# A change to a kernel

A Trainium2 kernel in Tile for eight cores. Each change is traced through the code before it is run; then its result is given, and at the end why.

## The inputs

From the reference program:

~~~python
kernel_name = 'mk_early_fusion_d1_tok_img768_r4_15b259'
~~~

The reference program's inputs, by name, type and shape, before any split over the cores:

~~~text
x: bfloat16 [32, 224, 224, 3]
txt: bfloat16 [32, 77, 192]
L0_tok_W: bfloat16 [192, 768]
L0_tok_b: bfloat16 [192]
L0_tok_cls_token: bfloat16 [1, 1, 192]
L0_tok_pos_embed: bfloat16 [1, 197, 192]
L0_attn_Wq: bfloat16 [192, 192]
L0_attn_bq: bfloat16 [192]
L0_attn_Wk: bfloat16 [192, 192]
L0_attn_bk: bfloat16 [192]
L0_attn_Wv: bfloat16 [192, 192]
L0_attn_bv: bfloat16 [192]
L0_attn_Wo: bfloat16 [192, 192]
L0_attn_bo: bfloat16 [192]
L0_ffn_Wsc: bfloat16 [192, 4]
L0_ffn_bsc: bfloat16 [4]
L0_ffn_W1c: bfloat16 [4, 192, 768]
L0_ffn_b1c: bfloat16 [4, 768]
L0_ffn_W2c: bfloat16 [4, 768, 192]
L0_ffn_b2c: bfloat16 [4, 192]
L0_ffn_Wsu: bfloat16 [192, 4]
L0_ffn_bsu: bfloat16 [4]
L0_ffn_W1u: bfloat16 [4, 192, 768]
L0_ffn_b1u: bfloat16 [4, 768]
L0_ffn_W2u: bfloat16 [4, 768, 192]
L0_ffn_b2u: bfloat16 [4, 192]
~~~

## The kernel

This version passes the check below.

~~~python
import numpy as np
import ml_dtypes
import concourse.bass as bass
from concourse import mybir
F32 = mybir.dt.float32
BF = mybir.dt.bfloat16
U16 = mybir.dt.uint16
I32 = mybir.dt.int32
ALU = mybir.AluOpType
ACTF = mybir.ActivationFunctionType
AX = mybir.AxisListType
NB = 4
S = 274
NT = NB * S
TT = 9
TW = TT * 128
D = 192
F = 768
CAP = 2192
NS = 1536
def input_shard_spec():
    return {
        "x": (("core_a", "core_b", "hbm"), None, None, None),
        "txt": (("core_a", "core_b", "hbm"), None, None),
    }
def _tables():
    bf = ml_dtypes.bfloat16
    r = np.arange(128)
    h4, half, j = r // 32, (r % 32) // 16, r % 16
    cs = np.zeros((128, 3, S), np.float32)
    s = np.arange(S, dtype=np.float32)
    for g in range(3):
        d = 64 * g + 16 * h4 + j
        inv = (1.0 / (np.float32(10000.0) ** ((d // 2).astype(np.float32) * 2.0 / D))).astype(np.float32)
        ang = s[None, :] * inv[:, None]
        sgn = np.where(d % 2 == 0, -1.0, 1.0)[:, None]
        cs[:, g, :] = np.where(half[:, None] == 0, np.cos(ang), sgn * np.sin(ang))
    ident = np.eye(128, dtype=np.float32)
    dup = ((r[:, None] // 32 == r[None, :] // 32) & (r[:, None] % 16 == r[None, :] % 16)).astype(np.float32)
    ind = np.zeros((2, TW), np.float32)
    for b in range(NB):
        ind[1, S * b] = 1.0
        ind[0, S * b + 1 : S * b + 197] = 1.0
    valid = np.zeros((128, TT), np.float32)
    tt = np.arange(TT)[None, :]
    valid[:] = ((tt // 3) * 384 + 3 * r[:, None] + tt % 3 < NT).astype(np.float32)
    tb = np.zeros((128, 264), np.float32)
    tb[:, 0:128] = r[:, None] < r[None, :]
    tb[:, 128:256] = r[:, None] % 16 == r[None, :] % 16
    tb[:, 256:264] = r[:, None] // 16 == np.arange(8)[None, :]
    tf = np.zeros((128, 192), np.float32)
    tf[:, 0:96] = 16 * np.arange(96)
    tf[:, 96:112] = np.arange(16) - 7.5
    tf[:, 112:121] = 128 * np.arange(9) - 2
    tf[:, 121:133] = np.arange(12)
    tf[:, 133] = r
    tf[:, 134] = r - 64
    tf[:, 136:154] = np.repeat(128 * (np.arange(9) - 9), 2)
    tf[:, 154:163] = (1 - valid) * 1536 - 7.5
    tf[:, 163:172] = valid
    return (
        cs.astype(bf),
        np.concatenate([ident, dup], 1).astype(bf),
        ind.astype(bf),
        tb.astype(bf),
        tf,
    )
def kernel(tc, ins, outs):
    nc = tc.nc
    out = outs[0]
    I = {k: v[tuple(slice(None) for _ in v.shape)] for k, v in ins.items()}
    cs_np, id_np, ind_np, tb_np, tf_np = _tables()
    cs_d = nc.inline_tensor(cs_np, name="cs_tab")
    id_d = nc.inline_tensor(id_np, name="id_tab")
    ind_d = nc.inline_tensor(ind_np, name="ind_tab")
    tb_d = nc.inline_tensor(tb_np, name="tb_tab")
    tf_d = nc.inline_tensor(tf_np, name="tf_tab")
    with tc.sbuf_pool(name="const", bufs=1) as cp, tc.sbuf_pool(name="work", bufs=3) as wp, tc.psum_pool(
        name="ps", bufs=1
    ) as pp:
        def cols(t):
            return slice(384 * (t // 3) + t % 3, 384 * (t // 3) + 384, 3)
        rot = [["m1"], 0]
        def m1(shape, dt=F32):
            rot[1] += 1
            tag = rot[0][rot[1] % len(rot[0])]
            return pp.tile(shape, dt, tag=tag, bufs=2 if tag == "m1" else 1, name="m1")
        WIDE, NARROW = ["m1", "O", "m1", "L"], ["m1"]
        def s2(shape, dt=F32):
            return pp.tile(shape, dt, tag="s2", bufs=2, name="s2")
        def ol(nm):
            return pp.tile([128, S], F32, tag=nm, bufs=1, name=nm)
        xr = cp.tile([112, 8, 672], BF, name="xr", tag="tB", bufs=1)
        xv = I["x"].rearrange("b (h e i) w c -> (b h e) i (w c)", e=2, i=8)
        idd = cp.tile([128, 256], BF, name="idd")
        ident, dup = idd[:, 0:128], idd[:, 128:256]
        wt = cp.tile([128, 2, F], BF, name="wt")
        wqk = cp.tile([128, 2, 2, D], BF, name="wqk")
        wv = cp.tile([128, 2, D], BF, name="wv")
        cs = cp.tile([128, 3, S], BF, name="cs")
        hb = nc.dram_tensor("hb_scratch", [NT, D], BF)
        hbv = hb[:, :].rearrange("(b s) d -> b s d", b=NB)
        add = cp.tile([128, TT, D], BF, name="add", tag="tG", bufs=1)
        ind = cp.tile([128, TW], BF, name="ind", tag="tH", bufs=1)
        bc = cp.tile([128, D], BF, name="bc")
        wos = cp.tile([128, 3, D], BF, name="wos")
        for q in range(2):
            nc.sync.dma_start(out=xr[:, :, 336 * q : 336 * q + 336], in_=xv[:, :, 336 * q : 336 * q + 336])
        nc.scalar.dma_start(out=idd[:], in_=id_d[:, :])
        nc.scalar.dma_start(out=wt[:, 0, :], in_=I["L0_tok_W"][0:128, :])
        nc.scalar.dma_start(out=wt[0:64, 1, :], in_=I["L0_tok_W"][128:192, :])
        for qk, nm in enumerate("qk"):
            w = I["L0_attn_W" + nm]
            nc.scalar.dma_start(out=wqk[:, 0, qk, :], in_=w[0:128, :])
            nc.sync.dma_start(out=wqk[0:64, 1, qk, :], in_=w[128:192, :])
            nc.sync.dma_start(
                out=wqk[64:65, 1, qk, :], in_=I["L0_attn_b" + nm].rearrange("(o d) -> o d", o=1)
            )
        dm = cp.tile([128, 8], F32, name="dm")
        nc.vector.memset(dm[:], 0.0)
        nc.scalar.preload_act_table_set("natural_log_exp_and_others")
        nc.vector.memset(ind[:], 0.0)
        nc.vector.memset(bc[:], 0.0)
        nc.vector.memset(add[96:128, 6:9, :], 0.0)
        nc.sync.dma_start(out=ind[0:2, :], in_=ind_d[:, :])
        nc.sync.dma_start(out=bc[0:1, :], in_=I["L0_tok_b"].rearrange("(o d) -> o d", o=1))
        nc.sync.dma_start(out=bc[1:2, :], in_=I["L0_tok_cls_token"][0, :, :])
        nc.scalar.dma_start(out=wv[:, 0, :], in_=I["L0_attn_Wv"][0:128, :])
        nc.sync.dma_start(out=wv[0:64, 1, :], in_=I["L0_attn_Wv"][128:192, :])
        nc.sync.dma_start(out=wv[64:65, 1, :], in_=I["L0_attn_bv"].rearrange("(o d) -> o d", o=1))
        nc.sync.dma_start(out=cs[:], in_=cs_d[:, :, :])
        XT = cp.tile([128, 6, TW], BF, name="XT", tag="tA", bufs=1)
        nc.gpsimd.memset(XT[:, :, NT:TW], 0.0)
        XTb = XT[:, :, 0:NT].rearrange("p s (b f) -> p s b f", b=NB)
        nc.gpsimd.memset(XTb[:, :, :, 197:S], 0.0)
        nc.gpsimd.memset(XTb[:, :, :, 0:1], 0.0)
        mhalf = cp.tile([128, 1], F32, name="mhalf")
        nc.gpsimd.memset(mhalf[:], -0.5)
        rk = cp.tile([128, 3, NB, 384], BF, name="rk", tag="tE", bufs=1)
        vt = cp.tile([128, NB, 3, 208], BF, name="vt", tag="tD", bufs=1)
        nc.vector.memset(vt[:, :, 2, :], 0.0)
        nc.vector.memset(vt[:, :, :, 192:208], 1.0)
        on32 = cp.tile([128, 32], BF, name="on32")
        nc.vector.memset(on32[:], 1.0)
        aT = cp.tile([128, 3, TW], BF, name="aT")
        nc.vector.memset(aT[:, :, NT:TW], 0.0)
        nc.vector.memset(wos[:], 0.0)
        for h4 in range(4):
            nc.sync.dma_start(
                out=wos[32 * h4 : 32 * h4 + 16, :, :],
                in_=I["L0_attn_Wo"].rearrange("(g h j) d -> h j g d", g=3, h=4)[h4],
            )
        nc.sync.dma_start(out=wos[112:113, 2, :], in_=I["L0_attn_bo"].rearrange("(o d) -> o d", o=1))
        NR = 3
        nrs = []
        for i in range(NR):
            n_ = cp.tile([128, 256], BF, name=f"nr{i}")
            nc.vector.memset(n_[:, 192:256], 0.0)
            nc.vector.memset(n_[:, 192:193], 1.0)
            nrs.append(n_)
        wz = cp.tile([128, 512], BF, name="wz")
        nc.vector.memset(wz[:], 0.0)
        rot[0] = WIDE
        for i in range(12):
            wps = m1([128, 512])
            nc.tensor.matmul(wps[:], lhsT=wz[:, 0:128], rhs=wz[:], start=True, stop=True)
        xq = cp.tile([112, 14, 3, 8, 16], BF, name="xq", tag="tC", bufs=1)
        xrv = xr[:].rearrange("p i (w t u) -> p t w i u", t=3, u=16)
        for hf in range(2):
            for th in range(3):
                (nc.gpsimd if th == 2 else nc.vector).tensor_copy(
                    out=xq[:, 7 * hf : 7 * hf + 7, th], in_=xrv[:, th, 7 * hf : 7 * hf + 7]
                )
        nc.gpsimd.dma_start(out=hbv[:, 0:197, :], in_=I["L0_tok_pos_embed"][0:1, :, :].broadcast_to([NB, 197, D]))
        nc.gpsimd.dma_start(out=hbv[:, 197:S, :], in_=I["txt"])
        nc.gpsimd.memset(rk[:, :, :, S:384], 0.0)
        nc.sync.dma_start(
            out=add[:, 0:6, :].rearrange("p (c i) d -> p c (i d)", c=2),
            in_=hb[0:768, :].rearrange("(c p i) d -> p c (i d)", c=2, i=3),
        )
        nc.sync.dma_start(
            out=add[0:109, 6:9, :].rearrange("p i d -> p (i d)"),
            in_=hb[768:1095, :].rearrange("(p i) d -> p (i d)", i=3),
        )
        nc.sync.dma_start(out=add[109:110, 6, :], in_=hb[1095:1096, :])
        wtp = cp.tile([128, 2, 16, 48], BF, name="wtp")
        wtq = cp.tile([128, 2, 3, 16, 16], BF, name="wtq")
        for k, P in ((0, 128), (1, 64)):
            for c in range(3):
                nc.vector.tensor_copy(
                    out=wtp[0:P, k].rearrange("p i (j c) -> p i j c", c=3)[:, :, :, c],
                    in_=wt[0:P, k, 256 * c : 256 * c + 256].rearrange("p (i j) -> p i j", i=16),
                )
            nc.scalar.copy(out=wtq[0:P, k], in_=wtp[0:P, k].rearrange("p i (t u) -> p t i u", t=3))
        ws = cp.tile([128, 6, D], BF, name="ws")
        for th in range(3):
            ps = m1([128, 2, D], BF)
            for e in range(2):
                for k, P in ((0, 128), (1, 64)):
                    nc.tensor.transpose(
                        ps[:, e, 128 * k : 128 * k + P],
                        wtq[0:P, k, th, 8 * e : 8 * e + 8, :].rearrange("p i u -> p (i u)"),
                        ident[0:P, 0:P],
                    )
            nc.scalar.copy(out=ws[:, 2 * th : 2 * th + 2, :], in_=ps[:])
        for hf in range(2):
            for th in range(3):
                ps = s2([128, 7, 112], BF)
                for w in range(7):
                    nc.tensor.transpose(
                        ps[:, w, :], xq[:, 7 * hf + w, th].rearrange("p i u -> p (i u)"), ident[0:112, 0:112]
                    )
                pv = ps[:].rearrange("p w (b h e) -> p e b h w", b=NB, e=2)
                for e in range(2):
                    dst = (
                        XT[:, 2 * th + e, 0:NT]
                        .rearrange("p (b f) -> p b f", b=NB)[:, :, 1:197]
                        .rearrange("p b (h w) -> p b h w", w=14)[:, :, :, 7 * hf : 7 * hf + 7]
                    )
                    if e:
                        nc.scalar.copy(out=dst, in_=pv[:, e])
                    else:
                        nc.vector.tensor_copy(out=dst, in_=pv[:, e])
        sqk = cp.tile([128, 2, 2, 12, 2, 16], BF, name="sqk")
        for kk, P in ((0, 128), (1, 65)):
            sv = wqk[0:P, kk].rearrange("p q (h j) -> p q h j", j=16)
            nc.vector.tensor_copy(out=sqk[0:P, kk, :, :, 0, :], in_=sv)
            for qk in range(2):
                sp_ = wqk[0:P, kk, qk].rearrange("p (h i two) -> p h i two", h=12, two=2)
                op_ = sqk[0:P, kk, qk, :, 1, :].rearrange("p h (i two) -> p h i two", two=2)
                nc.vector.tensor_copy(out=op_[:, :, :, 0], in_=sp_[:, :, :, 1])
                nc.vector.tensor_copy(out=op_[:, :, :, 1], in_=sp_[:, :, :, 0])
        h = cp.tile([128, TT, D], F32, name="h")
        hnT = cp.tile([128, 2, TW], BF, name="hnT")
        qf = cp.tile([128, 3, NT], BF, name="qf", tag="tF", bufs=1)
        lnc = [0]
        def stats(t):
            st_ = wp.tile([128, 6], F32, name="st")
            nc.vector.bn_stats(out=st_[:], in_=h[:, t, :])
            mv = wp.tile([128, 2], F32, name="mv", bufs=4)
            nc.vector.bn_aggr(out=mv[:], in_=st_[:])
            rs = wp.tile([128, 1], F32, name="rs", bufs=4)
            nc.gpsimd.tensor_scalar_add(rs[:], mv[:, 1:2], 1e-5)
            nc.gpsimd.tensor_tensor(out=rs[:], in0=rs[:], in1=mhalf[:], op=ALU.pow)
            return mv, rs
        def norm(t, mvrs, dst):
            mv, rs = mvrs
            nr = nrs[lnc[0] % NR]
            lnc[0] += 1
            nc.vector.tensor_scalar(
                out=nr[:, 0:D], in0=h[:, t, :], scalar1=mv[:, 0:1], scalar2=rs[:], op0=ALU.subtract, op1=ALU.mult
            )
            ps = m1([128, 2, 128], BF)
            nc.tensor.transpose(ps[:, 0, :], nr[:, 0:128], ident)
            nc.tensor.transpose(ps[:, 1, :], nr[:, 128:256], ident)
            nc.scalar.copy(out=dst, in_=ps[:])
        held = {}
        def frontA(t):
            z = m1([128, D])
            for s in range(6):
                nc.tensor.matmul(
                    z[:], lhsT=XT[:, s, cols(t)], rhs=ws[:, s, :], start=(s == 0), stop=False
                )
            nc.tensor.matmul(z[:], lhsT=ind[:, cols(t)], rhs=bc[:], start=False, stop=True)
            nc.vector.tensor_tensor(out=h[:, t, :], in0=z[:], in1=add[:, t, :], op=ALU.add)
            held[t] = stats(t)
        def frontB(t):
            norm(t, held.pop(t), hnT[:, :, cols(t)])
        def proj(b, g, qk):
            ps = m1([128, S])
            for kk, P in ((0, 128), (1, 65)):
                nc.tensor.matmul(
                    ps[:],
                    lhsT=sqk[0:P, kk, qk, 4 * g : 4 * g + 4].rearrange("p h f j -> p (h f j)"),
                    rhs=hnT[0:P, kk, S * b : S * b + S],
                    start=(kk == 0),
                    stop=(kk == 1),
                )
            return ps
        def qproj(b, g):
            ps = proj(b, g, 0)
            nc.vector.tensor_tensor(out=qf[:, g, S * b : S * b + S], in0=ps[:], in1=cs[:, g, :], op=ALU.mult)
        def kproj(b, g):
            ps = proj(b, g, 1)
            kf = wp.tile([128, S], BF, name="kf")
            nc.vector.tensor_tensor(out=kf[:], in0=ps[:], in1=cs[:, g, :], op=ALU.mult)
            held["k", b, g] = kf
        def kdup(b, g):
            ps2 = m1([128, S])
            nc.tensor.matmul(ps2[:], lhsT=dup, rhs=held.pop(("k", b, g))[:], start=True, stop=True)
            nc.scalar.copy(out=rk[:, g, b, 0:S], in_=ps2[:])
        def vproj(b, kt):
            m = min(128, S - 128 * kt)
            ps = m1([128, D])
            for kk, P in ((0, 128), (1, 65)):
                nc.tensor.matmul(
                    ps[0:m, :],
                    lhsT=hnT[0:P, kk, S * b + 128 * kt : S * b + 128 * kt + m],
                    rhs=wv[0:P, kk, :],
                    start=(kk == 0),
                    stop=(kk == 1),
                )
            nc.vector.tensor_copy(out=vt[0:m, b, kt, 0:192], in_=ps[0:m, :])
        OFF = (0, 274, 420)
        pts = {}
        OL = {}
        def score(b, g, hp):
            c0 = S * b
            sp = s2([128, 2, 512])
            for kt in range(3):
                for hh in range(2):
                    r0 = 32 * (2 * hp + hh)
                    n = S - 128 * kt
                    nc.tensor.matmul(
                        sp[:, hh, OFF[kt] : OFF[kt] + n],
                        lhsT=rk[r0 : r0 + 32, g, b, 128 * kt : 128 * kt + 128],
                        rhs=qf[r0 : r0 + 32, g, c0 + 128 * kt : c0 + S],
                        start=True,
                        stop=True,
                        skip_group_check=True,
                    )
            pt = wp.tile([128, 2, 548], BF, name="pt", bufs=4)
            nc.scalar.activation(out=pt[:, :, 0:438], in_=sp[:, :, 0:438], func=ACTF.Exp, scale=0.25)
            pm = pt[:].rearrange("p h (k c) -> p h k c", c=274)[:, :, :, 0:128]
            nc.gpsimd.affine_select(
                out=pm, in_=pm, pattern=[[0, 2], [0, 2], [1, 128]], compare_op=ALU.is_ge, fill=0.0, base=0,
                channel_multiplier=-1,
            )
            pm2 = pt[:, :, 420:438]
            nc.gpsimd.affine_select(
                out=pm2, in_=pm2, pattern=[[0, 2], [1, 18]], compare_op=ALU.is_ge, fill=0.0, base=0,
                channel_multiplier=-1,
            )
            pts[b, g, hp] = pt
        def av(b, g, hp):
            if hp == 0:
                OL[b, g] = (ol("O"), ol("L"))
            O, L = OL[b, g]
            pt = pts.pop((b, g, hp))
            for dst in (O, L):
                for kt in range(3):
                    for hh in range(2):
                        h4 = 2 * hp + hh
                        n = S - 128 * kt
                        c = 16 * (4 * g + h4)
                        nc.tensor.matmul(
                            dst[32 * h4 : 32 * h4 + 32, 128 * kt : S],
                            lhsT=vt[:, b, kt, c : c + 32] if dst is O else on32[:],
                            rhs=pt[:, hh, OFF[kt] : OFF[kt] + n],
                            start=(kt == 0),
                            stop=(kt == 2),
                            skip_group_check=True,
                        )
            if hp == 1:
                del OL[b, g]
                rl = wp.tile([128, S], F32, name="rl")
                nc.scalar.activation(out=rl[:], in_=L[:], func=ACTF.Ln)
                nc.scalar.activation(out=rl[:], in_=rl[:], func=ACTF.Exp, scale=-1.0)
                nc.vector.tensor_tensor(out=aT[:, g, S * b : S * b + S], in0=O[:], in1=rl[:], op=ALU.mult)
        w1a = cp.tile([128, 8, F], BF, name="w1a")
        w1b = cp.tile([65, 8, F], BF, name="w1b")
        w2 = cp.tile([128, 8, 6, D], BF, name="w2")
        b2 = cp.tile([128, 2, D], BF, name="b2")
        wr0 = cp.tile([128, 8], BF, name="wr0")
        wr1 = cp.tile([65, 8], BF, name="wr1")
        tf = cp.tile([128, 192], F32, name="tf")
        tb = cp.tile([128, 264], BF, name="tb")
        on128 = cp.tile([128, 128], BF, name="on128")
        gT = cp.tile([128, 2, TW + 8], BF, name="gT")
        st = cp.tile([128, 2, 4], F32, name="stt")
        lg = cp.tile([128, TT, 2, 4], F32, name="lg")
        tri, msel, m8 = tb[:, 0:128], tb[:, 128:256], tb[:, 256:264]
        hi96, lo16, k9, i12 = tf[:, 0:96], tf[:, 96:112], tf[:, 112:121], tf[:, 121:133]
        pcol, pm64, tcon, inval, valid = tf[:, 133:134], tf[:, 134:135], tf[:, 136:154], tf[:, 154:163], tf[:, 163:172]
        def load_ffn():
            nc.sync.dma_start(out=tf[:], in_=tf_d[:, :])
            nc.sync.dma_start(out=tb[:], in_=tb_d[:, :])
            for ci, c in enumerate("cu"):
                e0 = 4 * ci
                nm = "L0_ffn_Ws" + c
                nc.sync.dma_start(out=wr0[:, e0 : e0 + 4], in_=I[nm][0:128, :])
                nc.sync.dma_start(out=wr1[0:64, e0 : e0 + 4], in_=I[nm][128:192, :])
                nc.sync.dma_start(out=wr1[64:65, e0 : e0 + 4], in_=I["L0_ffn_bs" + c].rearrange("(o e) -> o e", o=1))
                W1 = I["L0_ffn_W1" + c]
                nc.sync.dma_start(out=w1a[:, e0 : e0 + 4, :], in_=W1[:, 0:128, :].rearrange("e k f -> k e f"))
                nc.sync.dma_start(out=w1b[0:64, e0 : e0 + 4, :], in_=W1[:, 128:192, :].rearrange("e k f -> k e f"))
                nc.sync.dma_start(
                    out=w1b[64:65, e0 : e0 + 4, :], in_=I["L0_ffn_b1" + c].rearrange("(o e) f -> o e f", o=1)
                )
                for e in range(4):
                    nc.sync.dma_start(
                        out=w2[:, e0 + e, :, :], in_=I["L0_ffn_W2" + c][e].rearrange("(m p) d -> p m d", p=128)
                    )
                nc.sync.dma_start(out=b2[64:68, ci, :], in_=I["L0_ffn_b2" + c])
        def ffn_consts():
            nc.gpsimd.memset(b2[0:64], 0.0)
            nc.gpsimd.tensor_copy(
                out=b2[0:64, :, 128:192], in_=ident[0:64, 0:64].unsqueeze(1).broadcast_to([64, 2, 64])
            )
            nc.gpsimd.memset(on128[:], 1.0)
            nc.gpsimd.memset(gT[64:128, 1, TW : TW + 2], 1.0)
            nc.gpsimd.memset(gT[:, 0, TW : TW + 2], 0.0)
            nc.gpsimd.memset(gT[0:64, 1, TW : TW + 2], 0.0)
            nc.gpsimd.memset(st[:], 0.0)
        def woA(t):
            z = m1([128, D])
            for g in range(3):
                nc.tensor.matmul(
                    z[:], lhsT=aT[:, g, cols(t)], rhs=wos[:, g, :], start=(g == 0), stop=(g == 2)
                )
            nc.vector.tensor_tensor(out=h[:, t, :], in0=z[:], in1=h[:, t, :], op=ALU.add)
            held["w", t] = stats(t)
        def woB(t):
            norm(t, held.pop(("w", t)), gT[:, :, 128 * t : 128 * t + 128])
        def woC(t):
            ps = m1([128, 8])
            nc.tensor.matmul(ps[:], lhsT=gT[:, 0, 128 * t : 128 * t + 128], rhs=wr0[:], start=True, stop=False)
            nc.tensor.matmul(ps[:], lhsT=gT[0:65, 1, 128 * t : 128 * t + 128], rhs=wr1[:], start=False, stop=True)
            nc.vector.tensor_copy(out=lg[:, t].rearrange("p c e -> p (c e)"), in_=ps[:])
        P = lambda f, *a: (lambda: f(*a))
        def qkv(b):
            return (
                [P(kproj, b, 0), P(qproj, b, 0), P(kdup, b, 0), P(kproj, b, 1), P(qproj, b, 1), P(kdup, b, 1)]
                + [P(kproj, b, 2), P(qproj, b, 2), P(kdup, b, 2)]
                + [P(vproj, b, kt) for kt in range(3)]
            )
        frontA(0)
        frontA(1)
        frontB(0)
        frontA(2)
        frontB(1)
        frontB(2)
        for f in qkv(0):
            f()
        load_ffn()
        ffn_consts()
        nop = [lambda: None]
        def wo3(a, b, c):
            return [P(woA, a), P(woA, b), P(woB, a), P(woA, c), P(woB, b), P(woC, a), P(woB, c), P(woC, b), P(woC, c)]
        def fr3(a, b, c):
            return [P(frontA, a), P(frontA, b), P(frontB, a), P(frontA, c), P(frontB, b), P(frontB, c)]
        fills = [
            fr3(3, 4, 5) + qkv(1),
            fr3(6, 7, 8) + qkv(2),
            nop * 6 + qkv(3)[:6] + wo3(0, 1, 2)[:3] + qkv(3)[6:] + wo3(0, 1, 2)[3:],
            nop * 4 + wo3(3, 4, 5),
        ]
        rot[0] = NARROW
        units = [(b, g, hp) for b in range(NB) for g in range(3) for hp in range(2)]
        LAG = 2
        for k in range(len(units) + LAG):
            if k < len(units):
                score(*units[k])
                fl = fills[units[k][0]]
                i = k % 6
                n = len(fl)
                lo_, hi_ = n * i // 6, n * (i + 1) // 6
                for f in fl[lo_:hi_]:
                    f()
            if k >= LAG:
                av(*units[k - LAG])
        rot[0] = WIDE
        for f in wo3(6, 7, 8):
            f()
        YT = [cp.tile([128, 2, NS + 16], BF, name=f"YT{l}", tag=("tD", "tE")[l], bufs=1) for l in range(2)]
        for l in range(2):
            nc.gpsimd.memset(YT[l][:, :, NS : NS + 16], 0.0)
        mx = cp.tile([128, TT, 2], F32, name="mx")
        nc.vector.tensor_reduce(out=mx[:], in_=lg[:], axis=AX.X, op=ALU.max)
        df = cp.tile([128, TT, 4], F32, name="df")
        nc.vector.tensor_tensor(
            out=df[:], in0=lg[:, :, 0, :], in1=mx[:, :, 0:1].broadcast_to([128, TT, 4]), op=ALU.subtract
        )
        nc.scalar.activation(out=df[:], in_=df[:], func=ACTF.Exp)
        mxb = mx[:].unsqueeze(3).broadcast_to([128, TT, 2, 4])
        eq = cp.tile([128, TT, 2, 4], F32, name="eq")
        nc.vector.tensor_tensor(out=eq[:], in0=lg[:], in1=mxb, op=ALU.is_equal)
        oh = cp.tile([128, TT, 2, 4], BF, name="oh")
        cm = cp.tile([128, TT, 2], F32, name="cm")
        nc.vector.tensor_copy(out=oh[:, :, :, 0], in_=eq[:, :, :, 0])
        nc.vector.tensor_tensor(out=oh[:, :, :, 1], in0=eq[:, :, :, 1], in1=eq[:, :, :, 0], op=ALU.is_gt)
        nc.vector.tensor_tensor(out=cm[:], in0=eq[:, :, :, 1], in1=eq[:, :, :, 0], op=ALU.max)
        nc.vector.tensor_tensor(out=oh[:, :, :, 2], in0=eq[:, :, :, 2], in1=cm[:], op=ALU.is_gt)
        nc.vector.tensor_tensor(out=cm[:], in0=cm[:], in1=eq[:, :, :, 2], op=ALU.max)
        nc.vector.tensor_tensor(out=oh[:, :, :, 3], in0=eq[:, :, :, 3], in1=cm[:], op=ALU.is_gt)
        oh8 = oh[:].rearrange("p t c e -> p t (c e)")
        oh72 = oh[:].rearrange("p t c e -> p (t c e)")
        nc.vector.tensor_tensor(out=oh8, in0=oh8, in1=valid.unsqueeze(2).broadcast_to([128, TT, 8]), op=ALU.mult)
        pc = cp.tile([128, TT], F32, name="pc")
        nc.vector.tensor_reduce(out=pc[:], in_=df[:], axis=AX.X, op=ALU.add)
        nc.vector.reciprocal(out=pc[:], in_=pc[:])
        v4 = cp.tile([128, 4, TT], F32, name="v4")
        ohc = oh[:, :, 0, :].rearrange("p t e -> p e t")
        nc.vector.tensor_tensor(
            out=v4[:], in0=ohc, in1=pc[:].unsqueeze(1).broadcast_to([128, 4, TT]), op=ALU.mult
        )
        every = cp.tile([128, 8, 36], F32, name="every")
        ev = cp.tile([128, 4, 72], F32, name="ev")
        hs = [cp.tile([128, 2, NS], BF, name=f"hs{l}", tag=("tB", "tC")[l], bufs=1) for l in range(2)]
        idx = [cp.tile([128, 96], U16, name=f"idx{l}") for l in range(2)]
        idt = cp.tile([128, TT, 2, 8], U16, name="idt")
        eji = cp.tile([128, 24], I32, name="eji")
        with tc.collective(replica_groups=[list(range(8))], shared_outs=[every[:]], sems=1) as cc:
            (recv,) = cc.sems
            cc.remote_dma_broadcast_einops(
                every[:], v4[:].rearrange("p e t -> p (e t)"), remote_sem=recv, repeat="R p f -> S p R f"
            )
            tot = cp.tile([128, 8], BF, name="tot")
            with nc.allow_low_precision(reason="counts up to 9 are exact in bf16"):
                nc.vector.tensor_reduce(out=tot[:], in_=oh72.rearrange("p (t x) -> p x t", x=8), axis=AX.X, op=ALU.add)
            pr = m1([128, 80])
            nc.tensor.matmul(pr[:, 0:72], lhsT=tri, rhs=oh72, start=True, stop=False, skip_group_check=True)
            for j in range(1, TT):
                nc.tensor.matmul(
                    pr[:, 8 * j : 72], lhsT=on128[:], rhs=oh72[:, 0 : 72 - 8 * j], start=False, stop=(j == TT - 1),
                    skip_group_check=True,
                )
            nc.tensor.matmul(pr[:, 72:80], lhsT=on128[:], rhs=tot[:], start=True, stop=True, skip_group_check=True)
            kc = cp.tile([128, 8, 9], BF, name="kc")
            nc.vector.tensor_tensor(
                out=kc[:], in0=pr[:, 72:80].unsqueeze(2).broadcast_to([128, 8, 9]),
                in1=k9.unsqueeze(1).broadcast_to([128, 8, 9]), op=ALU.is_gt,
            )
            nb = cp.tile([128, 2, 4], F32, name="nb")
            nc.vector.tensor_reduce(out=nb[:].rearrange("p l e -> p (l e)"), in_=kc[:], axis=AX.X, op=ALU.add)
            nc.vector.tensor_copy(out=st[:, :, 1:4], in_=nb[:, :, 0:3])
            nc.vector.tensor_tensor(out=st[:, :, 2:4], in0=st[:, :, 2:4], in1=nb[:, :, 0:2], op=ALU.add)
            nc.vector.tensor_tensor(out=st[:, :, 3:4], in0=st[:, :, 3:4], in1=nb[:, :, 0:1], op=ALU.add)
            t1 = cp.tile([128, TT, 8], F32, name="t1")
            nc.vector.scalar_tensor_tensor(
                out=t1[:], in0=st[:].rearrange("p l e -> p (l e)").unsqueeze(1).broadcast_to([128, TT, 8]),
                scalar=128.0, in1=pr[:, 0:72].rearrange("p (t x) -> p t x", x=8), op0=ALU.mult, op1=ALU.add,
            )
            nc.vector.tensor_tensor(out=t1[:], in0=t1[:], in1=oh8, op=ALU.mult)
            sl = cp.tile([128, TT, 2], F32, name="sl")
            nc.vector.tensor_reduce(
                out=sl[:], in_=t1[:].rearrange("p t (l e) -> p t l e", l=2), axis=AX.X, op=ALU.add
            )
            nc.vector.tensor_tensor(
                out=sl[:], in0=sl[:], in1=inval.unsqueeze(2).broadcast_to([128, TT, 2]), op=ALU.add
            )
            hi = cp.tile([128, TT, 2], F32, name="hi")
            RND = 1.5 * 2.0**27
            nc.vector.tensor_scalar(out=hi[:], in0=sl[:], scalar1=RND, scalar2=RND, op0=ALU.add, op1=ALU.subtract)
            lo = cp.tile([128, TT, 2], F32, name="lo")
            nc.vector.tensor_tensor(out=lo[:], in0=sl[:], in1=hi[:], op=ALU.subtract)
            lo18 = lo[:].rearrange("p t l -> p (t l)")
            A = cp.tile([128, 18, 16], BF, name="A")
            nc.vector.tensor_tensor(
                out=A[:], in0=lo18.unsqueeze(2).broadcast_to([128, 18, 16]),
                in1=lo16.unsqueeze(1).broadcast_to([128, 18, 16]), op=ALU.is_equal,
            )
            AA = cp.tile([128, 18, 2, 16], BF, name="AA")
            nc.vector.tensor_scalar_mul(AA[:, :, 0, :], A[:], pcol)
            nc.vector.tensor_tensor(
                out=AA[:, :, 1, :], in0=A[:], in1=tcon.unsqueeze(2).broadcast_to([128, 18, 16]), op=ALU.mult
            )
            B = [cp.tile([128, TT, 96], BF, name=f"B{l}") for l in range(2)]
            cj = cp.tile([128, 2, 12, 3], F32, name="cj")
            ejf = cp.tile([128, 2, 12], F32, name="ejf")
            for l in range(2):
                nc.vector.tensor_tensor(
                    out=B[l][:], in0=hi[:, :, l : l + 1].broadcast_to([128, TT, 96]),
                    in1=hi96.unsqueeze(1).broadcast_to([128, TT, 96]), op=ALU.is_equal,
                )
                ps = m1([128, 96])
                for t in range(TT):
                    nc.tensor.matmul(
                        ps[0:32, :], lhsT=AA[:, 2 * t + l].rearrange("p a b -> p (a b)"), rhs=B[l][:, t, :],
                        start=(t == 0), stop=(t == TT - 1),
                    )
                lim = wp.tile([32, 96], BF, name="lim")
                nc.vector.tensor_copy(out=lim[:], in_=ps[0:32, :])
                ps = m1([128, 96])
                nc.tensor.matmul(ps[:], lhsT=msel[0:32, :], rhs=lim[:], start=True, stop=True)
                nc.vector.tensor_scalar(
                    out=idx[l][:], in0=ps[:], scalar1=float(TW), scalar2=None, op0=ALU.add
                )
                for q in range(2):
                    for k in range(2):
                        nc.gpsimd.indirect_copy(
                            hs[l][:, k, 768 * q : 768 * q + 768], gT[:, k, 0 : TW + 2], idx[l][:, 48 * q : 48 * q + 48],
                            i_know_this_is_slow=True,
                        )
                if l == 0:
                    nc.vector.tensor_tensor(
                        out=cj[:], in0=i12.unsqueeze(1).unsqueeze(3).broadcast_to([128, 2, 12, 3]),
                        in1=st[:, :, 1:4].unsqueeze(2).broadcast_to([128, 2, 12, 3]), op=ALU.is_ge,
                    )
                    nc.vector.tensor_reduce(out=ejf[:], in_=cj[:], axis=AX.X, op=ALU.add)
                    nc.vector.tensor_copy(out=eji[:, 0:12], in_=ejf[:, 0, :])
                    nc.vector.tensor_scalar_add(eji[:, 12:24], ejf[:, 1, :], 4.0)
            for l in range(2):
                nc.gpsimd.tensor_scalar(
                    out=YT[l][64:128, 1, 0:NS].rearrange("p (j s) -> p j s", s=128),
                    in0=ejf[64:128, l, :].unsqueeze(2).broadcast_to([64, 12, 128]),
                    scalar1=pm64[64:128], scalar2=None, op0=ALU.is_equal,
                )
            RL = cp.tile([128, 2, 18, 8], BF, name="RL")
            m8b = m8.unsqueeze(1).broadcast_to([128, 18, 8])
            nc.vector.tensor_tensor(
                out=RL[:, 0], in0=lo18.unsqueeze(2).broadcast_to([128, 18, 8]), in1=m8b, op=ALU.mult
            )
            nc.vector.tensor_tensor(
                out=RL[:, 1], in0=hi[:].rearrange("p t l -> p (t l)").unsqueeze(2).broadcast_to([128, 18, 8]),
                in1=m8b, op=ALU.mult,
            )
            ps = m1([128, 144])
            for k in range(2):
                nc.tensor.matmul(
                    ps[:], lhsT=msel, rhs=RL[:, k].rearrange("p a b -> p (a b)"), start=(k == 0), stop=(k == 1)
                )
            nc.vector.tensor_scalar(
                out=idt[:].rearrange("p t l s -> p (t l s)"), in0=ps[:], scalar1=7.5, scalar2=None,
                op0=ALU.add,
            )
            cc.wait_inc(recv, 16, acquire=[every[:]])
        nc.vector.tensor_copy(
            out=ev[:].rearrange("p e (r t) -> p e r t", r=8),
            in_=every[:].rearrange("p r (e t) -> p e r t", e=4),
        )
        cand = cp.tile([128, 4], F32, name="cand")
        nc.vector.memset(cand[:], 0.5)
        NIT = 24
        def bisect(it):
            w = 2.0 ** (-it - 1)
            cmp_ = wp.tile([128, 4, 72], BF, name="cmp_")
            nc.vector.tensor_tensor(
                out=cmp_[:], in0=ev[:], in1=cand[:].unsqueeze(2).broadcast_to([128, 4, 72]), op=ALU.is_ge
            )
            cnt = wp.tile([128, 4], BF, name="cnt")
            with nc.allow_low_precision(reason="counts up to 72 are exact in bf16"):
                nc.vector.tensor_reduce(out=cnt[:], in_=cmp_[:], axis=AX.X, op=ALU.add)
            ps = m1([128, 4])
            nc.tensor.matmul(ps[:], lhsT=on128[:], rhs=cnt[:], start=True, stop=True)
            stp = wp.tile([128, 4], F32, name="stp")
            nc.vector.tensor_scalar(
                out=stp[:], in0=ps[:], scalar1=float(CAP), scalar2=w, op0=ALU.is_ge, op1=ALU.mult
            )
            nc.vector.scalar_tensor_tensor(
                out=cand[:], in0=stp[:], scalar=(-w / 2 if it + 1 < NIT else -w), in1=cand[:], op0=ALU.add, op1=ALU.add
            )
        _, ev_regs = nc.values_load_multi_w_load_instructions(
            eji[0:1, 0:24], engines=[mybir.EngineType.PE], min_val=0, max_val=7,
            skip_runtime_bounds_check_because="a sum of at most three comparisons plus 4 for the second list",
        )
        G = [cp.tile([128, 2, TW], BF, name=f"G{l}", tag=("tG", "tH")[l], bufs=1) for l in range(2)]
        tmp = cp.tile([128, TT, D], F32, name="tmp", tag="tF", bufs=1)
        ga_ = {}
        def stage1(j):
            l, jj = divmod(j, 12)
            p1 = s2([128, 2, 512])
            pf = p1[:].rearrange("p a b -> p (a b)")
            v = ev_regs[j]
            x0 = hs[l][:, 0, 128 * jj : 128 * jj + 128]
            x1 = hs[l][0:65, 1, 128 * jj : 128 * jj + 128]
            for m in range(6):
                o = pf[:, 128 * m : 128 * m + 128]
                nc.tensor.matmul(
                    o, lhsT=w1a[:, bass.ds(v, 1), 128 * m : 128 * m + 128].rearrange("p a b -> p (a b)"), rhs=x0,
                    start=True, stop=False, skip_group_check=True,
                )
                nc.tensor.matmul(
                    o, lhsT=w1b[:, bass.ds(v, 1), 128 * m : 128 * m + 128].rearrange("p a b -> p (a b)"), rhs=x1,
                    start=False, stop=True, skip_group_check=True,
                )
            ga = wp.tile([128, 6, 128], BF, name="ga")
            nc.scalar.activation(out=ga[:].rearrange("p a b -> p (a b)"), in_=pf[:, 0:768], func=ACTF.Gelu)
            ga_[j] = ga
        yb_ = {}
        def stage2(j):
            ga = ga_.pop(j)
            Y = m1([128, D])
            for m in range(6):
                nc.tensor.matmul(
                    Y[:], lhsT=ga[:, m, :], rhs=w2[:, bass.ds(ev_regs[j], 1), m, :].rearrange("p a b -> p (a b)"),
                    start=(m == 0), stop=(m == 5),
                )
            yb = wp.tile([128, D], BF, name="yb")
            nc.scalar.copy(out=yb[:], in_=Y[:])
            yb_[j] = yb
        def stage3(j):
            l, jj = divmod(j, 12)
            yb = yb_.pop(j)
            pt_ = m1([128, 2, 128], BF)
            nc.tensor.transpose(pt_[:, 0, :], yb[:, 0:128], ident)
            nc.tensor.transpose(pt_[0:64, 1, :], yb[:, 128:192], ident)
            nc.vector.tensor_copy(out=YT[l][:, 0, 128 * jj : 128 * jj + 128], in_=pt_[:, 0, :])
            nc.vector.tensor_copy(out=YT[l][0:64, 1, 128 * jj : 128 * jj + 128], in_=pt_[0:64, 1, :])
            if jj == 11:
                for q in range(2):
                    for k in range(2):
                        nc.gpsimd.indirect_copy(
                            G[l][:, k, 576 * q : 576 * q + 576], YT[l][:, k, :], idq[l][:, 36 * q : 36 * q + 36],
                            i_know_this_is_slow=True,
                        )
        idq = []
        for l in range(2):
            q_ = cp.tile([128, 72], U16, name=f"idq{l}")
            nc.vector.tensor_copy(out=q_[:].rearrange("p (t s) -> p t s", s=8), in_=idt[:, :, l, :])
            idq.append(q_)
        def back(l, t):
            z = m1([128, D])
            nc.tensor.matmul(
                z[:], lhsT=G[l][0:68, 1, 128 * t : 128 * t + 128], rhs=b2[0:68, l, :], start=True, stop=False,
                skip_group_check=True,
            )
            nc.tensor.matmul(
                z[:, 0:128], lhsT=G[l][:, 0, 128 * t : 128 * t + 128], rhs=ident, start=False, stop=True,
                skip_group_check=True,
            )
            return z
        for j in range(26):
            if j < 24:
                stage1(j)
            if 1 <= j < 25:
                stage2(j - 1)
            if j >= 2:
                stage3(j - 2)
            if j < NIT:
                bisect(j)
            if 16 <= j < 25:
                z = back(0, j - 16)
                nc.vector.tensor_tensor(out=tmp[:, j - 16, :], in0=z[:], in1=h[:, j - 16, :], op=ALU.add)
        dl = cp.tile([128, 4, TT], F32, name="dl")
        nc.vector.tensor_tensor(
            out=dl[:], in0=v4[:], in1=cand[:].unsqueeze(2).broadcast_to([128, 4, TT]), op=ALU.is_lt
        )
        nc.vector.tensor_tensor(out=dl[:], in0=dl[:], in1=ohc, op=ALU.mult)
        dr = cp.tile([128, TT], F32, name="dr")
        nc.vector.tensor_reduce(out=dr[:], in_=dl[:].rearrange("p e t -> p t e"), axis=AX.X, op=ALU.add)
        mine = cp.tile([128, TT, D], BF, name="mine")
        gath = cp.tile([128, 8, TT, D], BF, name="gath", tag="tA", bufs=1)
        for t in range(TT):
            z = back(1, t)
            nc.vector.scalar_tensor_tensor(
                out=mine[:, t, :], in0=z[:], scalar=dr[:, t : t + 1], in1=tmp[:, t, :], op0=ALU.mult, op1=ALU.add
            )
        ov = out[:, :, :].rearrange("b s d -> (b s) d").rearrange("(r n) d -> n r d", r=8)
        with tc.collective(replica_groups=[list(range(8))], shared_outs=[gath[:]], sems=3) as cc:
            for q in range(3):
                cc.remote_dma_broadcast_einops(
                    gath[:, :, 3 * q : 3 * q + 3, :], mine[:, 3 * q : 3 * q + 3, :], remote_sem=cc.sems[q],
                    repeat="R p t f -> S p R t f",
                )
            for q in range(3):
                cc.wait_inc(cc.sems[q], 16, acquire=[gath[:, :, 3 * q : 3 * q + 3, :]])
                n = (128, 128, 109)[q]
                half = n // 2
                for i, (p0, p1) in enumerate(((0, half), (half, n))):
                    (nc.sync, nc.scalar)[i].dma_start(
                        out=ov[384 * q + 3 * p0 : 384 * q + 3 * p1].rearrange("(p i) r d -> p r (i d)", i=3),
                        in_=gath[p0:p1, :, 3 * q : 3 * q + 3, :].rearrange("p r t d -> p r (t d)"),
                    )
            nc.sync.dma_start(out=ov[1095:1096], in_=gath[109:110, :, 6, :])
~~~

## The check

Each version is built for the chip and then run in the instruction-level simulator with its race detector on. The run must end, and the outputs must be finite and agree with the reference within bounds. A version can fail by a data race, a semaphore race, a deadlock, NaN or inf, wrong values, a read of memory that it has not written, or a refusal by the build. The simulator fills memory that was never written with NaN and refuses most reads of bytes that still belong to an earlier tile. Tile gives a tile its slot at its first write; tiles of one tag take their slots in the order in which the code first writes them, while other ready work may be reordered; a deadlock over slots is found when the kernel is built. The race detector takes semaphore waits and drains, with what follows from them, as order. Queue order serves between TensorE's matmuls and transposes, except in the row-tile case below; on another engine it does not order a compute instruction's write after an earlier compute instruction's read, whatever the distance. It also counts as data races, when nothing orders them, two engines on one PSUM bank and 32-partition quadrant, reads included; two matmuls from different row tiles of one tiling mode into one bank and quadrant; and two Pool instructions in which different Q7 cores both read or both write the same 16 partitions, the cores being counted from each operand's start partition. A wait on an engine's compute instruction covers its earlier compute instructions. Most reads of SBUF or PSUM bytes last written under another tensor's name are refused, padding included.

## Change 1, to the kernel above

~~~diff
--- before.py
+++ after.py
@@ -303,7 +303,6 @@
             nc.vector.tensor_copy(out=vt[0:m, b, kt, 0:192], in_=ps[0:m, :])
         OFF = (0, 274, 420)
         pts = {}
-        OL = {}
         def score(b, g, hp):
             c0 = S * b
             sp = s2([128, 2, 512])
@@ -332,31 +331,26 @@
                 channel_multiplier=-1,
             )
             pts[b, g, hp] = pt
-        def av(b, g, hp):
-            if hp == 0:
-                OL[b, g] = (ol("O"), ol("L"))
-            O, L = OL[b, g]
-            pt = pts.pop((b, g, hp))
-            for dst in (O, L):
+        def av(b, g):
+            O, L = ol("O"), ol("L")
+            pt = [pts.pop((b, g, hp)) for hp in range(2)]
+            for dst in (L, O):
                 for kt in range(3):
-                    for hh in range(2):
-                        h4 = 2 * hp + hh
+                    for h4 in range(4):
                         n = S - 128 * kt
                         c = 16 * (4 * g + h4)
                         nc.tensor.matmul(
                             dst[32 * h4 : 32 * h4 + 32, 128 * kt : S],
                             lhsT=vt[:, b, kt, c : c + 32] if dst is O else on32[:],
-                            rhs=pt[:, hh, OFF[kt] : OFF[kt] + n],
+                            rhs=pt[h4 // 2][:, h4 % 2, OFF[kt] : OFF[kt] + n],
                             start=(kt == 0),
                             stop=(kt == 2),
                             skip_group_check=True,
                         )
-            if hp == 1:
-                del OL[b, g]
-                rl = wp.tile([128, S], F32, name="rl")
-                nc.scalar.activation(out=rl[:], in_=L[:], func=ACTF.Ln)
-                nc.scalar.activation(out=rl[:], in_=rl[:], func=ACTF.Exp, scale=-1.0)
-                nc.vector.tensor_tensor(out=aT[:, g, S * b : S * b + S], in0=O[:], in1=rl[:], op=ALU.mult)
+            rl = wp.tile([128, S], F32, name="rl")
+            nc.scalar.activation(out=rl[:], in_=L[:], func=ACTF.Ln)
+            nc.scalar.activation(out=rl[:], in_=rl[:], func=ACTF.Exp, scale=-1.0)
+            nc.vector.tensor_tensor(out=aT[:, g, S * b : S * b + S], in0=O[:], in1=rl[:], op=ALU.mult)
         w1a = cp.tile([128, 8, F], BF, name="w1a")
         w1b = cp.tile([65, 8, F], BF, name="w1b")
         w2 = cp.tile([128, 8, 6, D], BF, name="w2")
@@ -424,14 +418,6 @@
                 + [P(kproj, b, 2), P(qproj, b, 2), P(kdup, b, 2)]
                 + [P(vproj, b, kt) for kt in range(3)]
             )
-        frontA(0)
-        frontA(1)
-        frontB(0)
-        frontA(2)
-        frontB(1)
-        frontB(2)
-        for f in qkv(0):
-            f()
         load_ffn()
         ffn_consts()
         nop = [lambda: None]
@@ -439,26 +425,32 @@
             return [P(woA, a), P(woA, b), P(woB, a), P(woA, c), P(woB, b), P(woC, a), P(woB, c), P(woC, b), P(woC, c)]
         def fr3(a, b, c):
             return [P(frontA, a), P(frontA, b), P(frontB, a), P(frontA, c), P(frontB, b), P(frontB, c)]
+        def mix(a, b):
+            o = []
+            n = max(len(a), len(b))
+            for i in range(n):
+                o += a[len(a) * i // n : len(a) * (i + 1) // n] + b[len(b) * i // n : len(b) * (i + 1) // n]
+            return o
+        for f in fr3(0, 1, 2) + mix(qkv(0), fr3(3, 4, 5)):
+            f()
         fills = [
-            fr3(3, 4, 5) + qkv(1),
-            fr3(6, 7, 8) + qkv(2),
-            nop * 6 + qkv(3)[:6] + wo3(0, 1, 2)[:3] + qkv(3)[6:] + wo3(0, 1, 2)[3:],
+            mix(qkv(1), fr3(6, 7, 8)),
+            qkv(2),
+            qkv(3)[:6] + wo3(0, 1, 2)[:3] + qkv(3)[6:] + wo3(0, 1, 2)[3:],
             nop * 4 + wo3(3, 4, 5),
         ]
         rot[0] = NARROW
         units = [(b, g, hp) for b in range(NB) for g in range(3) for hp in range(2)]
-        LAG = 2
-        for k in range(len(units) + LAG):
+        for k in range(len(units) + 2):
             if k < len(units):
                 score(*units[k])
                 fl = fills[units[k][0]]
                 i = k % 6
                 n = len(fl)
-                lo_, hi_ = n * i // 6, n * (i + 1) // 6
-                for f in fl[lo_:hi_]:
+                for f in fl[n * i // 6 : n * (i + 1) // 6]:
                     f()
-            if k >= LAG:
-                av(*units[k - LAG])
+            if k >= 3 and k % 2:
+                av(*units[k - 2][:2])
         rot[0] = WIDE
         for f in wo3(6, 7, 8):
             f()
~~~

### Trace

1. The hunks in order.
 - `OL = {}` is dropped.
 - `av(b, g, hp)` becomes `av(b, g)`: it takes both `pt` tiles, runs L before O and loops over four heads. It touches PSUM tags O and L, the `pt` slots (bufs=4) and `aT`.
 - The prologue of fronts 0..2 and `qkv(0)` is removed from before `load_ffn()` and reappears after it.
 - `mix` is new. The prologue becomes `fr3(0, 1, 2) + mix(qkv(0), fr3(3, 4, 5))`.
 - `fills` is rebuilt: entry 0 is a mix, entry 1 is `qkv(2)` alone, and entry 2 loses `nop * 6`.
 - The loop calls `av` at odd k from 3, after the fills of that k.

2. Heads in `av`. For h4 = 0..3 the operand is `pt[h4 // 2][:, h4 % 2, ...]`, so heads 0,1 come from hp=0 and heads 2,3 from hp=1, which matches `h4 = 2 * hp + hh`. Each matmul writes `dst[32 * h4 : 32 * h4 + 32, 128 * kt : S]`. Could one head's `start` clear another's partial sum? The Trainium skill's PSUM page gives the zero region as the bank times the quadrants written. Every head has its own quadrant, and each starts once at kt=0 with the full width 0:274, so kt=1 and kt=2 add. All contractions use 128 rows, so there is one row tile. O and L are separate tiles. This closes.

3. `pt` slots. Scores at k=0..3 fill four slots. At k=3, `units[1][:2]` is (0,0), and `pts.pop` takes (0,0,0) and (0,0,1). At k=4 `score` needs the slot of pt 0, whose readers were already issued at k=3. At k=5 pts 2,3,4,5 are live, and `av(0,1)` follows. The last trip, k=25, gives `units[23][:2]` = (3,2). The odd k from 3 to 25 make twelve calls for twelve (b,g) pairs. No slot cycle and no missing pair.

4. Prologue. After `fr3(0, 1, 2)`, `hnT` columns 0..383 are written, and `qkv(0)` reads 0..273. In `mix` with lengths 12 and 6, n=12: each trip gives one qkv item, and each odd trip also gives one front item. `frontA(3)`, `frontA(4)`, `frontB(3)` and the rest keep their order. At most two `mv`/`rs` pairs are held, within bufs=4. Between `kproj` and its `kdup` one `kf` is held, within bufs=3. The `m1` results are each read by the function that makes them. This closes.

5. Moving `load_ffn()` and `ffn_consts()` earlier. `b2[0:64]` is set by memset and `b2[64:68]` by DMA, so their partitions are disjoint. `ident` was loaded long before. None of the tiles there shares a tag with a tile still in use. Only issue position changes.

6. Fills 0 and 1. `qkv(1)` reads `hnT` 274..547, covered by fronts 0..5 in the prologue. Fronts 6..8 end in fill 0 by k=5. `qkv(2)` reads 548..821 in k=6..11, and `qkv(3)` reads 822..1095 in k=12..16; both are covered. Scores of batch 1 begin at k=6, after fill 0 ends at i=5, and batch 2's at k=12, after fill 1. This closes.

7. Fill 2 is `qkv(3)[:6] + wo3(0, 1, 2)[:3] + qkv(3)[6:] + wo3(0, 1, 2)[3:]`. The length is 12 + 9 = 21. Indices 0..5 are qkv items and index 6 is `woA(0)`. The slices at `n * i // 6` are: k=12 (i=0) 0..2; k=13 (i=1) 3..6, since 21*2//6 = 7; k=14 (i=2) 7..9. So `woA(0)` is issued at k=13.

8. What does `woA(0)` read? `lhsT=aT[:, g, cols(0)]` for g=0,1,2, with `cols(0)` = slice(0, 384, 3), i.e. columns 0,3,...,381. Columns 276..381 lie in batch 1 (274..547). Have all three g of batch 1 been written by then?
 - `av(1,0)` comes when units[7] is reached, at k=9.
 - `av(1,1)` comes for units[9], at k=11.
 - `av(1,2)` comes for units[11], at k=13.
 Within k=13 the order is `score`, then `for f in fl[...]`, then `if k >= 3 and k % 2: av(...)`. So `woA(0)` comes before `av(1,2)`.

9. Could other writes cover `aT[:, 2, 276:382]`? The only other write to `aT` is `nc.vector.memset(aT[:, :, NT:TW], 0.0)`, columns 1096..1151. `av(0,2)` at k=7 writes 0..273 only. So the g=2 matmul of `woA(0)` reads 36 columns that nothing has written. Dependencies follow the code's order, so the later write in `av(1,2)` waits for this read rather than the read for it. The fault is the same on every schedule. In the old code 27 items put `woA(0)` at index 12, run at k=14, after the batch-1 output at k=13; the removed `nop * 6` carried that distance.

10. Which symptom? `aT` has its own untagged slot, so the bytes are not another tensor's; they are simply never written and hold the NaN fill. The access is a read of memory that the program has not written. If not stopped there, NaN would pass through z into `h[:, 0, :]` and on to the output.

11. Fill 3: `nop * 4 + wo3(3, 4, 5)` has 13 items; i=2 takes 4..5, so `woA(3)` comes at k=20. It reads columns 384..767, batches 1 and 2, and `av(2,2)` is at k=19. This closes. `wo3(6, 7, 8)` follows the last `av` at k=25.

12. Weighing: the head merge, `pt` slots and fronts hold. The certain fault is the early `woA(0)` at k=13, reading the g=2 part of batch 1 before `av(1,2)` writes it. The forecast is a failure by reading never-written SBUF, with NaN as its alternative appearance.

Verdict before the run: it reads memory that it has not written, or goes out of bounds (chance of passing: 3 in 100).

### Result

The version read memory that it had not written, or went out of bounds.

~~~text
concourse.bass_interp.WorkerFailure: Worker process crashed during simulation: 1 (exit code 1), 2 (exit code 1), 3 (exit code 1), 4 (exit code 1), 5 (exit code 1), 6 (exit code 1), 7 (exit code 1), 8 (exit code 1)
Worker 1 raised RuntimeError: Attempt to read data for sbuf tensor aT_149 (id: 22) accessed memory that's partially uninitialized
(The other workers' errors are in this exception's `raised`, and on stderr.)
~~~

## Trying a fix

Steps 7 to 9 found it: the message's tensor `aT_149` is `aT`, whose g=2 columns from 276 are read by `woA(0)` before `av(1,2)`. The repair must move `woA(0)` from k=13 to k=14. Splitting `qkv(3)` at 7 does so without padding; fill 3 already keeps its distance.

~~~diff
--- before.py
+++ after.py
@@ -437,5 +437,5 @@
             mix(qkv(1), fr3(6, 7, 8)),
             qkv(2),
-            qkv(3)[:6] + wo3(0, 1, 2)[:3] + qkv(3)[6:] + wo3(0, 1, 2)[3:],
+            qkv(3)[:7] + wo3(0, 1, 2)[:3] + qkv(3)[7:] + wo3(0, 1, 2)[3:],
             nop * 4 + wo3(3, 4, 5),
         ]
~~~

The list keeps 21 items, so k=13 takes indices 3 to 6 and `woA(0)` at index 7 falls to k=14, after `av(1,2)`. One `kf` is now held across three `wo3` items, which use no `kf` slot. `qkv(3)` still ends at index 14, run at k=16, before batch 3 scores at k=18. The remaining risk is a race that the first fault hid, from the earlier FFN loads or the merged heads. Chance of passing: 88 in 100.

The patched version passed the check.

The run confirms that one index of delay is enough: `woA(0)` at k=14 reads written columns, and the merged heads and earlier FFN loads bring no second failure under the check. The patched version was not run on a chip. The patch cures the order itself. It gives up only the issue of `woA(0)` in the trip k=13; the merged `av` and the reordered prologue stay. The "must" in the try is too strong: calling `av` before the fills within each trip would also put `av(1,2)` ahead of `woA(0)` (not run). The printed code shows no other read of `aT` ahead of its write.

## Why change 1 failed

The rule comes from the check: a version can fail by a read of memory that it has not written. A producer placed later in the code cannot supply the read, because dependencies follow the code's order. Before the change, the `nop * 6` padding put the batch-1 output ahead of the first output projection.

A chip would be harmed: the code makes it add a projection of stale SBUF bytes into `h` (not run).

The trace in hindsight. Steps 7 to 9 decided it, and a recount agrees with them. Step 11 is false in one number: "It reads columns 384..767" should end at 765, since `cols(3)` steps by 3 from 384; its conclusion stands, with `av(2, 2)` at k=19 before k=20. The message settles step 10's alternative: the refused read came first, not NaN in an output. The patched version keeps the merged `av` and the moved prologue, so under the simulator's check what steps 2 to 6 cover raises no further failure. No step rested on left-out lines.

To carry over. When entries are added to, removed from or moved within a list sliced across loop trips, recompute the trip of each consumer and compare it with the trip, and the place within the trip, where its last producer is issued. Include the strided columns that reach into the next batch.
